# A change to a kernel

A Trainium2 kernel in raw Bass. Each change is traced through the code before it is run; then its result is given, and at the end why.

## The inputs

From the reference program:

~~~python
kernel_name = 'mk_seq_postln_d1_jaxref_r8_41af75'
~~~

The reference program's inputs, by name, type and shape:

~~~text
L0_attn_hidden_states: float32 [8, 512, 128]
L0_attn_W_in: float32 [512, 128]
L0_attn_conv_w: float32 [256, 4]
L0_attn_conv_b: float32 [256]
L0_attn_log_dt: float32 [256]
L0_attn_log_A_real: float32 [256, 8]
L0_attn_A_imag: float32 [256, 8]
L0_attn_C_re: float32 [256, 8]
L0_attn_C_im: float32 [256, 8]
L0_attn_D: float32 [256]
L0_attn_W_out: float32 [128, 256]
L0_ffn_gate_w: float32 [8, 128]
L0_ffn_gate_b: float32 [8]
L0_ffn_expert_bias: float32 [8]
L0_ffn_w1: float32 [8, 128, 512]
L0_ffn_b1: float32 [8, 512]
L0_ffn_w2: float32 [8, 512, 128]
L0_ffn_b2: float32 [8, 128]
~~~

## The kernel

This version passes the check below. Parts that the changes do not touch are left out, as marked.

~~~python
import math
from contextlib import ExitStack
import numpy as np
import concourse.bass as bass
from concourse import mybir
F32 = mybir.dt.float32
I32 = mybir.dt.int32
U32 = mybir.dt.uint32
ALU = mybir.AluOpType
ACT = mybir.ActivationFunctionType
AX = mybir.AxisListType
P = 128
BATCH, SEQ, DM = 8, 512, 128
CHAN, STATES, TAPS = 256, 8, 4
EXPERTS, DFF = 8, 512
TOKENS = BATCH * SEQ
CHUNK = P
CHUNKS = SEQ // CHUNK
TILES = TOKENS // P
PAIRS = TILES // 2
GH = 8
STRIPS, STRIP = 4, 32
PAIR = GH // STRIPS
GROUPS = CHAN // GH
LAGS = CHUNKS - 1
SCOLS = LAGS * BATCH
KLEN = CHUNK + 1
KROW = 2 * CHUNK
BLOCKS = TILES + EXPERTS - 1
# ... lines 30 to 34 left out
FILLS = (5, 5, 5, 4)
KINDS = EXPERTS + 1
# ... lines 37 to 43 left out
ROW = DM + 4
TOKEN_COL = DM
NO_TOKEN = 1 << 17
FCH = DFF // P
EPS = 1e-5
MAGIC = float(1.5 * 2 ** 23)
# ... lines 50 to 59 stand in the diff
FIRST = 2 * GH
EARLY = 14
UP_BANKS, SLOT_BANKS, DOWN_BANKS = (0, 1, 4, 5), (2, 3), (6, 7)
AHEAD = 2
HT_LEAD, F1_LEAD = 3, 2
ROWS_RING, OUT_RING, STAGE_RING, DEEP = 12, 12, 4, 4
X1_RING = 8
assert EARLY_BLOCKS == ROWS_RING and BLOCKS == 3 * ROWS_RING + 3
def wait_past(engine, semaphore, count):
    if not isinstance(count, int) or count > 0:
        engine.wait_ge(semaphore, count)
def wait_apart(engine, semaphore, count):
    if not isinstance(count, int) or count > 0:
        engine.wait_ge(semaphore, count)
# ... lines 74 to 82 stand in the diff
    with ctx:
        def sb(name, shape, dt=F32):
            return ctx.enter_context(nc.sbuf_tensor(name, shape, dt))
        def sem(name):
# ... lines 87 to 99 stand in the diff
        Ctab = CR[:, :].rearrange("p (g j) -> p g j", g=GROUPS)
# ... lines 101 to 106 stand in the diff
        decay = RE[:, 0:3 * 2048].rearrange("p (m c) -> p m c", m=LAGS)
        XT = sb("XT", [P, A_BATCH, XPAD + SEQ])
        Win = sb("Win", [P, 2 * CHAN])
# ... lines 110 to 116 stand in the diff
        prm = EN[:, 2816:2976].rearrange("p (i g) -> p i g", i=5)
        sm = EN[:, 2048:2816].rearrange("p (i g) -> p i g", i=24)
        smt = EN[:, 3584:3584 + 2 * GROUPS].rearrange("p (i g) -> p i g", i=2)
        quarter = sb("quarter", [P, 1])
        tau = sb("tau", [P, LAGS])
        jrow = EN[:, 2976:2976 + KLEN]
        phase = sb("phase", [P, 1])
# ... lines 124 to 134 stand in the diff
        Wo = Wx[:, :, :].rearrange("p t c -> p (t c)")[:, 0:2 * (DM + EXPERTS)].rearrange("p (j c) -> p j c", j=2)
        gwT = sb("gwT", [P, EXPERTS])
        gbias = sb("gbias", [P, 3, EXPERTS])
        XG = EN[:, 2816:3328].rearrange("p (k h t) -> p k h t", k=2, h=GH)
        YT = EN[:, 3328:3840].rearrange("p (k c) -> p k c", k=2)
        GT = RW[:, 0:2048].rearrange("p (s k c) -> p s k c", s=2, k=4)
# ... lines 141 to 146 left out
        ssq = sb("ssq", [P, 2, 4])
        sd = sb("sd", [P, 2, 4])
        rs = sb("rs", [P, 2, 4])
        LG = EN[:, 3712:3744].rearrange("p (k e) -> p k e", k=4)
        first = EN[:, 3744:3776].rearrange("p (k e) -> p k e", k=4)
        top = EN[:, 3776:3784].rearrange("p (i k) -> p i k", i=2)
        def late(at, shape, dt=F32):
# ... lines 154 to 159 left out
        brow = EN[:, 2200:2200 + BLOCKS + 1]
        row_steps = EN[:, 2240:2240 + (BLOCKS + 1) * KINDS].rearrange("p (b e) -> p b e", e=KINDS)
        back = EN[:, 2608:2608 + KINDS]
        base = EN[:, 2624:2624 + KINDS]
# ... lines 164 to 183 left out
        WS = stage_home[:, 0:STAGE_RING * DFF].rearrange("p (s c) -> p s c", s=STAGE_RING)
        HT = stage_home[:, 2048:2048 + DEEP * DFF].rearrange("p (s c) -> p s c", s=DEEP)
# ... lines 186 to 201 left out
        s_gwp = sem("gate_weights_centred")
        s_gw = sem("gate_weights_copied")
# ... lines 204 to 210 left out
        s_const = sem("constants_ready")
        s_pstep = sem("pool_step")
# ... lines 213 to 230 left out
        s_sel = sem("selectors_ready")
        s_kp = sem("kernel_rows_summed")
        s_kx = sem("kernel_rows_ready")
        s_kd = sem("kernel_rows_stored")
# ... lines 235 to 237 left out
        s_zlast = sem("last_gates_projected")
        s_silu = sem("silu_table_loaded")
# ... lines 240 to 247 stand in the diff
        s_bw = sem("state_turns_step")
        s_bs = sem("state_sines_ready")
        s_ba = sem("state_turns_absolute")
        s_be = sem("state_decay_ready")
        s_t = [sem(f"toeplitz_loaded{k}") for k in range(T_SLOTS)]
        s_bc = sem("group_tables_ready")
        s_s = sem("states_summed")
        s_v = sem("states_ready")
        s_y = sem("group_done")
        s_yc = sem("mixer_output_copied")
# ... lines 258 to 268 left out
        s_fill = sem("slots_emptied")
# ... lines 270 to 300 left out
        LOG_DT, LOG_A, A_IM, C_RE, C_IM = range(5)
# ... lines 302 to 330 left out
        def _(sp):
# ... lines 332 to 352 left out
            for b in range(A_BATCH, BATCH):
                turns = FILLS[b - A_BATCH]
                sp.wait_ge(s_a, (b - A_BATCH) * 2 + 2)
                load_batch(sp, b)
                sp.dma_start(rows_of[:, filled:filled + turns, :],
# ... lines 358 to 379 stand in the diff
            for n in range(QUADS - A_BATCH):
                sp.wait_ge(s_o, n * 4 + 4)
                load_batch(sp, n)
            last_row = EMPTY_ROW
            def load_slots(n, row):
# ... lines 385 to 388 left out
                sp.dma_start(XS[:, slot, :], slots_dram[bass.ds(row, P), :]).then_inc(s_xs[slot], 16)
# ... lines 390 to 400 left out
            for g in range(4, BLOCKS, 4):
                if g == EARLY_BLOCKS:
                    sp.wait_ge(s_be2, 2)
                    sp.wait_ge(s_first, 2)
                    for n in range(EARLY_QUADS, QUADS):
                        sp.wait_ge(s_sc[(n + A_BATCH) % BATCH], 64)
                rows = table_values(sp, first_row, g, last_row)
                experts = table_values(sp, bexp, g, EXPERTS - 1)
                for k in range(min(4, BLOCKS - g)):
                    load_slots(g + k, rows[k])
                    stage_weights(sp, g + k, experts[k])
            for k in range(OUT_RING):
                sp.wait_ge(s_out[k], 16 * ((BLOCKS - 1 - k) // OUT_RING + 1))
# ... lines 414 to 424 stand in the diff
            nc.gpsimd.memset(empties.rearrange("p (n c) -> p n c", c=ROW)[:, :, TOKEN_COL].bitcast(U32), NO_TOKEN)\
              .then_inc(s_empty, 1)
            nc.gpsimd.affine_select(out=mask16[:, :], in_=mask16[:, :], compare_op=ALU.is_ge, fill=0.0, base=0,
                                    pattern=[[-STRIP // 2, 2], [-STRIP, STRIPS], [-STATES, PAIR]], channel_multiplier=1).then_inc(s_pstep, 1)
            pool.wait_ge(s_pstep, 3)
            nc.gpsimd.affine_select(out=mask16[:, :], in_=mask16[:, :], compare_op=ALU.is_ge, fill=0.0, base=STATES - 1,
                                    pattern=[[STRIP // 2, 2], [STRIP, STRIPS], [STATES, PAIR]], channel_multiplier=-1).then_inc(s_pstep, 1)
            pool.wait_ge(s_pstep, 4)
            nc.gpsimd.tensor_tensor(mask8[:, :], mask16[:, 0:GH], mask16[:, GH:2 * GH], ALU.add).then_inc(s_const, 1)
            nc.gpsimd.memset(Sel, 0.0).then_inc(s_sel0, 1)
            nc.gpsimd.memset(Kx[:, :, :], 0.0).then_inc(s_const, 1)
            nc.gpsimd.memset(ident[:, :], 1.0)
            nc.gpsimd.memset(epscol[:, :], EPS)
            nc.gpsimd.memset(quarter[:, :], QUARTER).then_inc(s_pstep, 1)
            pool.wait_ge(s_pstep, 5)
            nc.gpsimd.affine_select(out=ident[:, :], in_=ident[:, :], compare_op=ALU.is_equal, fill=0.0, base=0,
                                    pattern=[[-1, P]], channel_multiplier=1).then_inc(s_const, 1)
            def group_tables(r, k):
# ... lines 443 to 453 stand in the diff
            def up_or_down(view, first_up, step_up, first_down, step_down):
                pairs = view.rearrange("p (q r) -> p r q", r=2)
                for r, at, step in ((0, first_up, step_up), (1, first_down, step_down)):
                    nc.gpsimd.iota(pairs[:, r, :], [[step, EXPERTS // 2]], base=at, channel_multiplier=0,
                                   allow_small_or_imprecise_dtypes=True)
            up_or_down(ebase, 0, REGION, 1 - REGION, -REGION)
            up_or_down(free_row, 0, REGION, 1 - REGION, -REGION)
            up_or_down(base[:, 0:EXPERTS], 0, REGION, REGION - P, REGION)
            up_or_down(back[:, 0:EXPERTS], -P, 0, P, 0)
            nc.gpsimd.memset(base[:, EXPERTS:], float(EMPTY_ROW))
            nc.gpsimd.memset(back[:, EXPERTS:], 0.0)
            nc.gpsimd.memset(row_steps[:, :, EXPERTS:], 0.0)
            for r, step in ((0, P), (1, -P)):
                nc.gpsimd.iota(row_steps[:, :, 0:EXPERTS].rearrange("p b (q r) -> p r b q", r=2)[:, r, :, :],
# ... lines 468 to 473 stand in the diff
            for k in range(2):
                group_tables(0, k)
            with pool.Fori(1, GROUPS // 2) as r:
# ... lines 477 to 479 left out
            def apart(columns):
                pauses[0] += 1
                nc.gpsimd.memset(pause[:, 0:columns], 0.0).then_inc(s_pause, 1)
# ... lines 483 to 491 left out
            def store(n):
# ... lines 493 to 496 left out
                pool.indirect_dma_start(
                    out_rows, bass.IndirectOffsetOnAxis(XS[:, n % ROWS_RING, TOKEN_COL:TOKEN_COL + 1].bitcast(U32), 0),
                    F[:, slot, :], None, bounds_check=TOKENS - 1, oob_is_err=False).then_inc(s_out[slot], 16)
            nc.gpsimd.memset(before, 0.0).then_inc(s_cconst, 1)
# ... lines 501 to 507 stand in the diff
            nc.gpsimd.memset(carry.rearrange("p (e k) -> p e k", e=EXPERTS)[:, :, 0], 0.0).then_inc(s_oc, 1)
            nc.gpsimd.memset(cnt[:, 5, EXPERTS:], 0.0)
            nc.gpsimd.memset(cnt[:, 1, EXPERTS:], MANY)
            nc.gpsimd.memset(x1_tokens[:, :, TOKEN_COL + 1:], 0.0)
            nc.gpsimd.iota(x1_tokens[:, :, TOKEN_COL].bitcast(U32), [[P, TILES]], base=0, channel_multiplier=1)\
# ... lines 513 to 526 left out
            for n in range(BLOCKS):
                store(n)
        @block.scalar
        def _(act):
            act.dma_start(Win[:, :], w_in_t).then_inc(s_win, 16)
# ... lines 532 to 538 stand in the diff
            act.wait_ge(s_ang, 1)
            nc.scalar.activation(smt[:, :, :], smt[:, :, :], ACT.Sin, scale=TWO_PI).then_inc(s_sin1, 1)
            def c_decay(groups):
                for g in groups:
                    last = nc.scalar.activation(Ctab[:, g, :], jrow[:, :], ACT.Exp, scale=sm[:, AR, g:g + 1])
                last.then_inc(s_ce, 1)
# ... lines 545 to 547 left out
            nc.scalar.activation(sm[:, PHI, :], sm[:, RAT, :], ACT.Arctan).then_inc(s_atan, 1)
            nc.scalar.activation(sm[:, T4, :], sm[:, T3, :], ACT.Sqrt).then_inc(s_hyp, 1)
# ... lines 550 to 572 left out
            def c_sines(half):
                part = turnsC[:, half * 16:half * 16 + 16, :].rearrange("p g j -> p (g j)")
                act.wait_ge(s_ct, half + 1)
                nc.scalar.activation(part, part, ACT.Sin, scale=TWO_PI).then_inc(s_cs, 1)
            def c_turns(half):
                act.wait_ge(s_phi, 1)
                for g in range(half * 16, half * 16 + 16):
                    last = nc.scalar.activation(turnsC[:, g, :], jrow[:, :], ACT.Identity, scale=sm[:, TURNS, g:g + 1],
# ... lines 581 to 606 left out
            keep_z(3, 1)
            act.wait_ge(s_bw, LAGS * 6)
# ... lines 609 to 628 stand in the diff
            act.wait_ge(s_xb, PAIRS)
            group_input(0, 1)
            act.wait_ge(s_silu, 1)
            act.wait_ge(s_z, PAIRS)
            def gate_silu(r):
                part = Z[:, bass.ds(r * 2 * GH, 2 * GH), :].rearrange("p c t -> p (c t)")
# ... lines 635 to 644 stand in the diff
            for k in range(2):
                group_product(GROUPS // 2 - 1, k)
            def copy_gated(s):
                at = quad_of(s, 0)
                if at:
                    n, slot, batch = at
                    wait_past(act, s_o, n * 4 - 4)
                    for j in range(2 if n else 1):
                        act.wait_ge(s_tp, n * 4 + (j * 2 + 2))
                        nc.scalar.activation(GT[:, slot, j * 2:j * 2 + 2, :].rearrange("p k c -> p (k c)"), bank[j],
                                             ACT.Copy).then_inc(s_gt, 1)
# ... lines 656 to 721 left out
        def _(dve):
            steps = [0]
            def done(instruction):
                steps[0] += 1
                instruction.then_inc(s_vstep, 1)
                dve.wait_ge(s_vstep, steps[0])
            tt = nc.vector.tensor_tensor
            ts = nc.vector.tensor_scalar
            stt = nc.vector.scalar_tensor_tensor
# ... lines 731 to 738 stand in the diff
            done(stt(v(AI), v(DT), TURN, prm[:, A_IM, :], ALU.mult, ALU.mult))
            nc.vector.tensor_copy(v(TURNS), v(AI)).then_inc(s_dec, 2)
            done(ts(smt[:, 1, :], v(AI), 0.5, None, ALU.mult))
            done(nc.vector.tensor_copy(smt[:, 0, :], v(AI)))
            done(ts(sm[:, T1:T1 + 2, :], smt[:, :, :], MAGIC, MAGIC, ALU.add, ALU.subtract))
            tt(smt[:, :, :], smt[:, :, :], sm[:, T1:T1 + 2, :], ALU.subtract).then_inc(s_ang, 1)
            dve.wait_ge(s_win, 16)
            dve.wait_ge(s_cwb, 2)
            for j in range(2):
                tt(Wx[:, j * 2:j * 2 + 2, :], Win[:, 0:CHAN].unsqueeze(1).to_broadcast([P, 2, CHAN]),
                   bank[6 + j][:, :].rearrange("p (t c) -> p t c", t=2), ALU.mult).then_inc(s_wx, 1)
# ... lines 750 to 756 left out
            def state_turns(i, step):
                lag = tau[:, LAG_ORDER[i] - 1:LAG_ORDER[i]]
                for half in range(2):
                    row = turns_row[:, half * 1024:half * 1024 + 1024].rearrange("p (s q) -> p s q", s=2)
                    part = Btab[:, LAG_ORDER[i] - 1, half * 2:half * 2 + 2, :, :, :].rearrange("p s r n g -> p s r (n g)")
                    cosine, sine = part[:, :, 0, :], part[:, :, 1, :]
                    if step:
                        dve.wait_ge(s_bw, i * 6 + ((step - 1) * 2 + half + 1))
                    if step == 0:
                        ts(cosine, row, lag, MAGIC, ALU.mult, ALU.add).then_inc(s_bw, 1)
                    elif step == 1:
                        ts(cosine, cosine, MAGIC, None, ALU.subtract).then_inc(s_bw, 1)
                    elif step == 2:
                        stt(sine, row, lag, cosine, ALU.mult, ALU.subtract).then_inc(s_bw, 1)
                    else:
                        stt(cosine, sine, -1.0, sine, ALU.mult, ALU.max).then_inc(s_bt, 1)
            dve.wait_ge(s_cb, 16)
# ... lines 774 to 779 stand in the diff
            done(nc.vector.reciprocal(v(T2), v(T1)))
            done(stt(v(EM1), v(TH), 2.0, v(T2), ALU.mult, ALU.mult))
            done(ts(v(ER), v(EM1), 1.0, None, ALU.add))
            dve.wait_ge(s_sin1, 1)
            done(stt(v(CM1), smt[:, 1, :], -2.0, smt[:, 1, :], ALU.mult, ALU.mult))
# ... lines 785 to 827 left out
            dve.wait_ge(s_const, 1)
            ts(v(PHI), v(PHI), phase[:, :], None, ALU.add).then_inc(s_phi, 1)
# ... lines 830 to 838 stand in the diff
                part, whole = turnsC[:, half * 16:half * 16 + 16, :], wholeC
                done(ts(whole, part, MAGIC, MAGIC, ALU.add, ALU.subtract))
                tt(part, part, whole, ALU.subtract).then_inc(s_ct, 1)
            def c_table(half):
                part = slice(half * 16, half * 16 + 16)
                dve.wait_ge(s_ce, 2)
                dve.wait_ge(s_cs, half + 1)
                tt(Ctab[:, part, :], Ctab[:, part, :], turnsC[:, part, :], ALU.mult).then_inc(s_c, 1)
# ... lines 847 to 873 left out
            bias(3, 0)
            dve.wait_ge(s_const, 2)
# ... lines 876 to 885 stand in the diff
            for at, signal in ((slice(0, FIRST), s_xfirst), (slice(FIRST, CHAN), s_xb)):
                tt(x_pairs[:, at, 1, :, BATCH - 1:].rearrange("p c j b -> p j (c b)"),
                   bank[X_BANKS[3]][:, :].rearrange("p (j c) -> p j c", j=2)[:, :, at],
                   cbias[:, at].unsqueeze(1).to_broadcast([P, 2, at.stop - at.start]), ALU.add).then_inc(signal, 1)
# ... lines 890 to 927 stand in the diff
                if at:
                    n, slot, batch = at
                    dve.wait_ge(s_sd, n + 1)
                    nc.vector.reciprocal(rs[:, slot, :], sd[:, slot, :]).then_inc(s_rs, 1)
# ... lines 932 to 983 left out
            def kinds_of(at, end):
                count = end - at
                shape = [P, count, KINDS]
# ... lines 987 to 998 left out
            def experts_of_blocks(at, end):
                count, each_kind, each_block, over, under, rows = kinds_of(at, end)
# ... lines 1001 to 1007 left out
            def rows_of_kinds(at, end):
                count, each_kind, each_block, over, under, rows = kinds_of(at, end)
                tt(c(4), c(4) if at else c(3), back, ALU.mult)
                done(tt(under, under, over, ALU.subtract))
                done(tt(c(4), c(4), base, ALU.add))
            def rows_of_blocks(at, end):
                count, each_kind, each_block, over, under, rows = kinds_of(at, end)
                done(tt(rows, row_steps[:, 0:count, :], each_kind(c(4)), ALU.add))
                done(tt(rows, rows, under, ALU.mult))
# ... lines 1017 to 1023 stand in the diff
            nc.vector.memset(rs[:, 0, :], 1.0).then_inc(s_f1, F1_LEAD)
            dve.wait_ge(s_f1, F1_LEAD)
            ts(full_from[:, 0, :], ebase, 1.0 / P, 0.5 - 0.5 / P, ALU.mult, ALU.add)
            done(ts(full_from[:, 1, :], ebase, 1.0 / P, 0.5 - 0.5 / P - (P - 1.0) / P, ALU.mult, ALU.add))
            dve.wait_ge(s_tp, 4)
            nc.vector.tensor_copy(GT[:, 0, 2:4, :].rearrange("p k c -> p (k c)"), bank[1]).then_inc(s_gt, 1)
# ... lines 1030 to 1046 left out
            def scales_of(n):
                last = min(n + 1, BLOCKS - 1)
                part = slice(n % DEEP, last % DEEP + 1)
# ... lines 1050 to 1092 left out
        def _(pe):
# ... lines 1094 to 1098 left out
            def project(i, k):
# ... lines 1100 to 1107 left out
                def project_x(j):
                    chunk = k % 2 * 2 + j
                    for tap in range(TAPS):
                        at = chunk * CHUNK + tap
                        last = mm(bank[X_BANKS[k]][:, j * CHAN:(j + 1) * CHAN], XT[:, slot, at:at + CHUNK], Wx[:, tap, :],
# ... lines 1113 to 1116 left out
                if n < PAIRS - 1:
                    for j in range(2):
                        last = project_x(j)
                        if n >= 2:
                            last = project_z(j)
# ... lines 1122 to 1132 left out
            for j in range(2):
                mm(bank[6 + j][:, :], one_row[:, :], cw_row[:, j * 512:j * 512 + 512], start=True, stop=True).then_inc(s_cwb, 1)
# ... lines 1135 to 1140 left out
            pe.wait_ge(s_pad, 1)
            steps = [(i, k) for i in range(4) for k in range(4)]
# ... lines 1143 to 1218 stand in the diff
                    n, slot, batch = at
                    for k in range(4):
                        wait_past(pe, s_gt, n * 2 + (k // 2 - 1))
                        for j in range(2):
                            at = (k % 2) * 256 + j * P
                            last = nc.tensor.transpose(bank[k // 2][:, at:at + P], X[:, j * P:j * P + P, batch + k * BATCH],
                                                       ident[:, :])
                        last.then_inc(s_tp, 1)
            def output_projection(s):
                at = quad_of(s, 1)
                if at:
# ... lines 1230 to 1234 left out
                    for k in range(4):
# ... lines 1236 to 1238 left out
                        for j in range(2):
                            last = mm(projected(slot, k), GT[:, slot, k, j * P:j * P + P], Wo[:, j, :], start=False,
                                      stop=(j == 1))
                        last.then_inc(s_o, 1)
            def count(s):
# ... lines 1244 to 1316 left out
def kernel(**inputs):
# ... lines 1318 to 1322 left out
    def by_group(x):
        return x.reshape((GH, GROUPS) + x.shape[1:]).swapaxes(0, 1).reshape(x.shape)
# ... lines 1325 to 1329 left out
    laid = {
        "hidden_t": hidden.transpose(2, 0, 1),
        "w_in_t": _np.concatenate([by_group(w_in[:CHAN]), by_group(w_in[CHAN:])]).T,
        "conv_w": by_group(a["L0_attn_conv_w"]).T,
        "conv_b": by_group(a["L0_attn_conv_b"])[None],
# ... lines 1335 to 1341 stand in the diff
        "expert_bias": a["L0_ffn_expert_bias"][None],
        "w1": a["L0_ffn_w1"],
        "b1": a["L0_ffn_b1"].reshape(EXPERTS, FCH, P).transpose(2, 0, 1).reshape(P, EXPERTS * FCH),
        "w2": a["L0_ffn_w2"].reshape(EXPERTS, FCH, P, DM).transpose(2, 0, 1, 3).reshape(P, EXPERTS * FCH * DM),
        "b2": a["L0_ffn_b2"].reshape(1, EXPERTS * DM),
# ... lines 1347 to 1352 left out
        args.append(nc.dram_tensor(name, x.shape, _mybir.dt.from_np(x.dtype), kind="ExternalInput").ap())
# ... lines 1354 to 1357 left out
~~~

## The check

Each version is built for the chip and then run in the instruction-level simulator with its race detector on. The run must end, and the outputs must be finite and agree with the reference within bounds. A version can fail by a data race, a semaphore race, a deadlock, NaN or inf, wrong values, a read of memory that it has not written, or a refusal by the build. The simulator fills memory that was never written with NaN and refuses most reads of bytes that still belong to an earlier tile.

## Change 1, to the kernel above

~~~diff
--- before.py
+++ after.py
@@ -50,10 +50,12 @@
 TWO_PI = 6.2831850
 QUARTER = float(math.pi / 2)
 TURN = float(1.0 / (2.0 * math.pi))
-T_SLOTS = 8
+T_SLOTS = 4
+T_HOMES = (1, 3, 0, 2)
+POOL_LAGS = 2
+HALF = P // 2
 LAG_ORDER = (3, 1, 2)
 X_BANKS, Z_BANKS = (4, 5, 0, 1), (2, 3, 6, 7)
-LEAD = 3
 WARMING = 3
 A_BATCH = 4
 XPAD = TAPS - 1
@@ -74,9 +76,10 @@
         engine.nop(nofuse=True)
 def build(nc, hidden_t, w_in_t, conv_w, conv_b, states, d_skip, w_out, gate_w_t,
           gate_b, expert_bias, w1, b1, w2, b2, out):
-    kext = nc.dram_tensor("kernel_rows", [CHAN, KROW], F32).ap()
+    kext = nc.dram_tensor("kernel_rows", [P, KROW, 2], F32).ap()
     rows_dram = nc.dram_tensor("decay_and_turns", [2, P * GROUPS], F32).ap()
-    toeplitz = bass.AP(kext.tensor, 0, [[1, P], [KROW, CHAN], [1, CHUNK]])
+    def toeplitz(pair, first, columns):
+        return bass.AP(kext.tensor, pair * GH * KROW * 2 + first * 2, [[2, HALF], [KROW * 2, GH], [1, 2 * columns]])
     slots_dram = nc.dram_tensor("dispatched_rows", [SLOT_ROWS, ROW], F32).ap()
     out_rows = out.rearrange("b l d -> (b l) d")
     ctx = ExitStack()
@@ -87,13 +90,13 @@
             return ctx.enter_context(nc.semaphore(name))
         banks = ctx.enter_context(nc.psum_tensor("banks", [P, 8 * 512], F32))
         bank = [banks[:, i * 512:(i + 1) * 512] for i in range(8)]
-        def backwards(i, at, count):
-            return bass.AP(banks[:, :].tensor, i * 512 + at, [[8 * 512, P], [CHUNK, count], [-1, CHUNK]])
+        def both_backwards(k):
+            return bass.AP(banks[:, :].tensor, k * 512 + CHUNK - 1, [[8 * 512, P], [2 * 512, 2], [-1, CHUNK]])
         X = sb("X", [P, CHAN, TILES])
         Z = sb("Z", [P, CHAN, TILES])
         BR = sb("BR", [P, 3 * 4096])
         CR = sb("CR", [P, GROUPS * KLEN])
-        TR = sb("TR", [P, T_SLOTS * GH * CHUNK])
+        TR = sb("TR", [P, T_SLOTS * GH * 2 * CHUNK])
         RE = sb("RE", [P, 4096 + 3840])
         RW, EN = RE[:, 0:4096], RE[:, 4096:]
         Btab = BR[:, :].rearrange("p (m s r n g) -> p m s r n g", m=3, s=STRIPS, r=2, g=GROUPS)
@@ -101,6 +104,7 @@
         turnsC = BR[:, 0:GROUPS * KLEN].rearrange("p (g j) -> p g j", g=GROUPS)
         wholeC = BR[:, GROUPS * KLEN:GROUPS * KLEN + 16 * KLEN].rearrange("p (g j) -> p g j", g=16)
         Tring = TR[:, :].rearrange("p (s h u) -> p s h u", s=T_SLOTS, h=GH)
+        Tpairs = TR[:, :].rearrange("p (s h u j) -> p s h u j", s=T_SLOTS, h=GH, j=2)
         Sel = TR[:, 0:1024].rearrange("p (g c) -> p g c", g=GROUPS)
         decay_row = RW[:, 0:2048]
         turns_row = RW[:, 2048:4096]
@@ -110,7 +114,7 @@
         Wx = sb("Wx", [P, TAPS, CHAN])
         cbias = sb("cbias", [P, CHAN])
         BC = Wx[:, :, :].rearrange("p t c -> p (t c)").rearrange("p (k m c) -> p k m c", k=2, m=4)
-        V = Win[:, 0:2 * GH * SCOLS].rearrange("p (k h c) -> p k h c", k=2, h=GH)
+        V = Win[:, 0:2 * PAIR * TILES].rearrange("p (k h c) -> p k h c", k=2, h=PAIR)
         empties = TR[:, 1024:1024 + FILL_ROWS * ROW]
         cw_row = TR[0:1, 5120:5120 + TAPS * CHAN]
         one_row = TR[0:1, 6144:6144 + P]
@@ -124,11 +128,12 @@
         epscol = sb("epscol", [P, 1])
         mask16 = sb("mask16", [P, 2 * GH])
         mask8 = sb("mask8", [P, GH])
-        Kx = TR[:, 4096:4096 + 2 * KROW].rearrange("p (j c) -> p j c", j=2)
+        maskp = sb("maskp", [P, PAIR])
+        Kx = TR[:, 4096:4096 + 2 * KROW].rearrange("p (c j) -> p c j", j=2)
         dskip = sb("dskip", [P, 2])
         ident = sb("ident", [P, P])
         LATE = 2048 + 384
-        before = Win[:, 2 * GH * SCOLS:]
+        before = Win[:, 3 * P:]
         ones = EN[:, 2048:2176]
         w_out_d = cbias[:, :]
         centre = sb("centre", [P, DM + EXPERTS])
@@ -240,8 +245,9 @@
         s_xg = sem("group_input_ready")
         s_tm = sem("toeplitz_multiplied")
         s_yt = sem("product_copied")
-        s_yt0 = sem("first_product_zeroed")
-        s_cc = sem("output_table_ready")
+        s_ap = sem("states_applied")
+        s_tz = sem("toeplitz_zeroed")
+        s_bl = sem("last_lag_table_ready")
         s_zs = sem("gates_ready")
         s_z = sem("z_ready")
         s_bt = sem("state_turns_ready")
@@ -358,22 +364,21 @@
                              empties.unsqueeze(1).to_broadcast([P, turns, FILL_ROWS * ROW])).then_inc(s_fill, 16)
                 filled += turns
             sp.wait_ge(s_kx, 3)
-            sp.dma_start(kext.rearrange("(j p) c -> p j c", p=P), Kx[:, :, :]).then_inc(s_kd, 16)
+            sp.dma_start(kext, Kx[:, :, :]).then_inc(s_kd, 16)
             sp.wait_ge(s_kd, 16)
             sp.wait_ge(s_fill, 16 * len(FILLS))
-            def load_toeplitz(r, k):
-                group = r * T_SLOTS + k
-                if not isinstance(r, int):
-                    sp.wait_ge(s_tm, group - (T_SLOTS - 1))
-                sp.dma_start(Tring[:, k, :, :], toeplitz[:, bass.ds(group * GH, GH), :]).then_inc(s_t[k], 16)
-            for k in range(T_SLOTS):
-                load_toeplitz(0, k)
+            def load_toeplitz(pair):
+                slot, home = pair % T_SLOTS, T_HOMES[pair % T_SLOTS]
+                wait_past(sp, s_tm, (pair - T_SLOTS) * 2 + 2)
+                sp.dma_start(Tring[0:HALF, home, :, :], toeplitz(pair, 0, CHUNK)).then_inc(s_t[slot], 16)
+                sp.dma_start(Tring[HALF:, home, :, 0:CHUNK], toeplitz(pair, HALF, HALF)).then_inc(s_t[slot], 16)
+            for pair in range(T_SLOTS):
+                load_toeplitz(pair)
             sp.wait_ge(s_xb, PAIRS)
             sp.dma_start(w_out_d, w_out).then_inc(s_wo, 16)
-            with sp.Fori(1, GROUPS // T_SLOTS) as r:
-                for k in range(T_SLOTS):
-                    load_toeplitz(r, k)
-            sp.wait_ge(s_y, GROUPS + 1)
+            for pair in range(T_SLOTS, GROUPS // 2):
+                load_toeplitz(pair)
+            sp.wait_ge(s_y, GROUPS)
             sp.dma_start(B1, b1).then_inc(s_b1, 16)
             sp.dma_start(W2.rearrange("p e q -> p (e q)"), w2).then_inc(s_ew, 16)
             sp.dma_start(B2.rearrange("p e d -> p (e d)"), b2.to_broadcast([P, EXPERTS * DM])).then_inc(s_ew, 16)
@@ -414,11 +419,10 @@
         @block.gpsimd
         def _(pool):
             nc.gpsimd.memset(XT[:, :, 0:XPAD], 0.0).then_inc(s_pad, 1)
-            nc.gpsimd.iota(jrow[:, :], [[1, KLEN]], base=0, channel_multiplier=0, allow_small_or_imprecise_dtypes=True)
+            nc.gpsimd.iota(jrow[:, :], [[-1, KLEN]], base=CHUNK, channel_multiplier=0, allow_small_or_imprecise_dtypes=True)
             nc.gpsimd.iota(tau[:, :], [[CHUNK, LAGS]], base=CHUNK - 1, channel_multiplier=-1,
                            allow_small_or_imprecise_dtypes=True)\
               .then_inc(s_pad, 1)
-            nc.gpsimd.memset(YT[:, 1, 64:], 0.0).then_inc(s_yt0, 1)
             nc.gpsimd.memset(mask16[:, :], 1.0).then_inc(s_pstep, 1)
             nc.gpsimd.memset(empties, 0.0).then_inc(s_pstep, 1)
             pool.wait_ge(s_pstep, 2)
@@ -443,11 +447,18 @@
                 g = r * 2 + k
                 wait_apart(pool, s_s, g - 1)
                 one = bass.ds(g, 1)
-                falls = decay.rearrange("p m (s n g) -> p (m s) n g", s=STRIPS, g=GROUPS)[:, :, :, one].rearrange("p m n g -> p m (n g)")
+                falls = decay[:, 0:POOL_LAGS, :].rearrange("p m (s n g) -> p (m s) n g", s=STRIPS, g=GROUPS)[:, :, :, one]\
+                             .rearrange("p m n g -> p m (n g)")
                 nc.gpsimd.tensor_tensor(
-                    BC[:, k, 0:LAGS, :].rearrange("p m (s r n) -> p (m s) r n", s=STRIPS, r=2),
-                    Btab[:, :, :, :, :, one].rearrange("p m s r n g -> p (m s) r (n g)"),
-                    falls.unsqueeze(2).to_broadcast([P, LAGS * STRIPS, 2, PAIR * STATES]), ALU.mult).then_inc(s_bc, 1)
+                    BC[:, k, 0:POOL_LAGS, :].rearrange("p m (s r n) -> p (m s) r n", s=STRIPS, r=2),
+                    Btab[:, 0:POOL_LAGS, :, :, :, one].rearrange("p m s r n g -> p (m s) r (n g)"),
+                    falls.unsqueeze(2).to_broadcast([P, POOL_LAGS * STRIPS, 2, PAIR * STATES]), ALU.mult).then_inc(s_bc, 1)
+            def zero_corner(home):
+                nc.gpsimd.memset(Tring[HALF:, home, :, CHUNK:], 0.0).then_inc(s_tz, 1)
+            pool.wait_ge(s_const, 3)
+            for slot in range(2):
+                zero_corner(T_HOMES[slot])
+            pool.wait_ge(s_tz, 2)
             pool.wait_ge(s_c, 2)
             nc.gpsimd.memset(ones, 1.0)
             nc.gpsimd.iota(erow, [[-1, EXPERTS]], base=EXPERTS, channel_multiplier=0, allow_small_or_imprecise_dtypes=True)
@@ -468,6 +479,11 @@
                                [[step, BLOCKS + 1], [0, EXPERTS // 2]], base=0, channel_multiplier=0,
                                allow_small_or_imprecise_dtypes=True)
             nc.gpsimd.iota(brow, [[1, BLOCKS + 1]], base=0, channel_multiplier=0, allow_small_or_imprecise_dtypes=True)
+            pool.wait_ge(s_kd, 16)
+            pool.wait_ge(s_fill, 16 * len(FILLS))
+            for slot in range(2, T_SLOTS):
+                zero_corner(T_HOMES[slot])
+            pool.wait_ge(s_tz, T_SLOTS)
             pool.wait_ge(s_a, PAIRS)
             pool.wait_ge(s_bs, LAGS * 2)
             pool.wait_ge(s_be, LAGS)
@@ -501,7 +517,7 @@
             pool.wait_ge(s_cconst, 1)
             nc.gpsimd.affine_select(out=before, in_=before, compare_op=ALU.is_gt, fill=-1.0, base=0, pattern=[[1, P]],
                                     channel_multiplier=-1).then_inc(s_cconst, 1)
-            pool.wait_ge(s_yc, GROUPS + LEAD)
+            pool.wait_ge(s_yc, GROUPS)
             nc.gpsimd.memset(OH[:, :, :, 4], 0.0)
             nc.gpsimd.memset(carry, 1.0).then_inc(s_oc, 1)
             pool.wait_ge(s_oc, 1)
@@ -532,7 +548,7 @@
             for b in range(2):
                 load_batch(act, b)
             act.wait_ge(s_params, 16)
-            nc.scalar.activation(sm[:, DT, :], prm[:, LOG_DT, :], ACT.Exp).then_inc(s_yt, LEAD)
+            nc.scalar.activation(sm[:, DT, :], prm[:, LOG_DT, :], ACT.Exp)
             nc.scalar.activation(sm[:, EA, :], prm[:, LOG_A, :], ACT.Exp).then_inc(s_exp1, 1)
             act.wait_ge(s_dec, 1)
             nc.scalar.activation(sm[:, TH, :], sm[:, AR, :], ACT.Tanh, scale=0.5).then_inc(s_tanh, 1)
@@ -609,20 +625,17 @@
             for lag in (1, 0):
                 state_decay(lag)
             nc.scalar.activation(ssq[:, 0, 0:1], epscol[:, :], ACT.Silu).then_inc(s_silu, 1)
-            nc.scalar.activation(ssq[:, 1, 0:1], epscol[:, :], ACT.Copy).then_inc(s_cc, LEAD)
             keep_z(3, 2)
             def group_input(r, k):
                 g = r * 2 + k
-                wait_past(act, s_s, g - 1)
+                wait_past(act, s_tm, g - 1)
                 nc.scalar.activation(XG[:, k, :, :], X[:, bass.ds(g * GH, GH), :], ACT.Silu).then_inc(s_xg, 1)
             def group_product(r, k):
                 g = r * 2 + k
-                wait_past(act, s_y, g)
-                nc.scalar.activation(BC[:, k, LAGS, :], Ctab[:, bass.ds(g, 1), 1:KLEN].rearrange("p g j -> p (g j)"),
-                                     ACT.Copy).then_inc(s_cc, 1)
-                act.wait_ge(s_tm, g + 1)
-                later_first = backwards(k, CHUNK - 1, 2)
-                nc.scalar.activation(YT[:, k, :].rearrange("p (j u) -> p j u", j=2), later_first, ACT.Copy).then_inc(s_yt, 1)
+                act.wait_ge(s_ap, g + 1)
+                wait_past(act, s_y, g - 1)
+                nc.scalar.activation(YT[:, k, :].rearrange("p (j u) -> p j u", j=2), both_backwards(k), ACT.Copy)\
+                  .then_inc(s_yt, 1)
             act.wait_ge(s_xfirst, 1)
             group_input(0, 0)
             keep_z(3, 3)
@@ -635,10 +648,11 @@
                 nc.scalar.activation(part, part, ACT.Silu).then_inc(s_zs, 1)
             def groups_and_gate(r):
                 for k in range(2):
+                    group_input(r + 1, k)
                     group_product(r, k)
-                    group_input(r + 1, k)
                 gate_silu(r + 1)
             gate_silu(0)
+            act.wait_ge(s_s, 1)
             groups_and_gate(0)
             with act.Fori(1, GROUPS // 2 - 1) as r:
                 groups_and_gate(r)
@@ -731,8 +745,6 @@
             v = lambda i: sm[:, i, :]
             nc.vector.memset(Wx[:, 0, :], 0.0).then_inc(s_warm, 1)
             nc.vector.memset(one_row[:, :], 1.0).then_inc(s_one, 1)
-            nc.vector.memset(rs[:, 0, :], 1.0).then_inc(s_v, LEAD)
-            nc.vector.memset(rs[:, 1, :], 1.0).then_inc(s_yc, LEAD)
             dve.wait_ge(s_exp1, 1)
             dve.wait_ge(s_params, 16)
             done(stt(v(AR), v(DT), -1.0, v(EA), ALU.mult, ALU.mult))
@@ -774,6 +786,7 @@
             dve.wait_ge(s_const, 1)
             done(nc.vector.tensor_reduce(phase[:, :], mask16[:, GH:2 * GH], AX.X, ALU.add))
             done(ts(phase[:, :], phase[:, :], 0.25, 0.25, ALU.mult, ALU.add))
+            done(nc.vector.tensor_reduce(maskp[:, :], mask8[:, :].rearrange("p (s h) -> p h s", h=PAIR), AX.X, ALU.add))
             dve.wait_ge(s_ang, 1)
             dve.wait_ge(s_tanh, 1)
             done(ts(v(T1), v(TH), -1.0, 1.0, ALU.mult, ALU.add))
@@ -830,9 +843,13 @@
             dve.wait_ge(s_hyp, 1)
             done(tt(v(AMP), v(T4), v(DEN), ALU.mult))
             dve.wait_ge(s_sel0, 1)
-            at = bass.AP(TR[:, :].tensor, 0, [[T_SLOTS * GH * CHUNK, P], [4 * 32, GROUPS // 4], [32 + GH, 4], [1, GH]])
-            tt(at, v(AMP).rearrange("p (a b) -> p a b", b=4).unsqueeze(3).to_broadcast([P, GROUPS // 4, 4, GH]),
-               mask16[:, 0:GH].unsqueeze(1).unsqueeze(1).to_broadcast([P, GROUPS // 4, 4, GH]), ALU.mult).then_inc(s_sel, 1)
+            amplitudes = v(AMP).rearrange("p (a b j) -> p a b j", b=4, j=2)
+            shape = [P, GROUPS // 8, 4, GH]
+            for j in range(2):
+                at = bass.AP(TR[:, :].tensor, j * STRIP, [[T_SLOTS * GH * 2 * CHUNK, P], [8 * STRIP, GROUPS // 8],
+                                                          [2 * STRIP + GH, 4], [1, GH]])
+                tt(at, amplitudes[:, :, :, j].unsqueeze(3).to_broadcast(shape),
+                   mask16[:, 0:GH].unsqueeze(1).unsqueeze(1).to_broadcast(shape), ALU.mult).then_inc(s_sel, 1)
             def c_fraction(half):
                 dve.wait_ge(s_cl, half + 1)
                 wait_past(dve, s_ct, half)
@@ -876,10 +893,9 @@
             dve.wait_ge(s_late, 64)
             dve.wait_ge(s_kp, 1)
             for j in range(2):
-                nc.vector.tensor_copy(Kx[:, j:j + 1, 0:CHUNK], backwards(j, CHUNK - 1, 1))\
-                  .then_inc(s_kx, 1)
+                nc.vector.tensor_copy(Kx[:, 0:CHUNK, j], bank[j][:, 0:CHUNK]).then_inc(s_kx, 1)
             dve.wait_ge(s_kx, 2)
-            tt(Kx[:, :, CHUNK - 1], Kx[:, :, CHUNK - 1], dskip[:, :], ALU.add).then_inc(s_kx, 1)
+            tt(Kx[:, CHUNK - 1, :], Kx[:, CHUNK - 1, :], dskip[:, :], ALU.add).then_inc(s_kx, 1)
             for k in range(1, 3):
                 bias(3, k)
             dve.wait_ge(s_a, PAIRS)
@@ -890,38 +906,57 @@
             def states(r, k):
                 g = r * 2 + k
                 dve.wait_ge(s_s, g + 1)
-                wait_past(dve, s_y, g)
-                shape = [P, STRIPS, PAIR, SCOLS]
-                stt(V[:, k, :, :].rearrange("p (s h) c -> p s h c", s=STRIPS),
-                    bank[6 + k][:, 0:PAIR * SCOLS].rearrange("p (h c) -> p h c", h=PAIR).unsqueeze(1).to_broadcast(shape),
-                    sm[:, AMP, bass.ds(g, 1)],
-                    mask8[:, :].rearrange("p (s h) -> p s h", s=STRIPS).unsqueeze(3).to_broadcast(shape), ALU.mult, ALU.mult)\
+                wait_past(dve, s_ap, g - 1)
+                stt(V[:, k, :, BATCH:], bank[6 + k][:, 0:PAIR * SCOLS].rearrange("p (h c) -> p h c", h=PAIR),
+                    sm[:, AMP, bass.ds(g, 1)], maskp[:, :].unsqueeze(2).to_broadcast([P, PAIR, SCOLS]), ALU.mult, ALU.mult)\
                     .then_inc(s_v, 1)
+            def last_lag(r, k):
+                g = r * 2 + k
+                wait_past(dve, s_s, g - 1)
+                one = bass.ds(g, 1)
+                falls = decay[:, POOL_LAGS, :].rearrange("p (s n g) -> p s n g", s=STRIPS, g=GROUPS)[:, :, :, one]\
+                             .rearrange("p s n g -> p s (n g)")
+                tt(BC[:, k, POOL_LAGS, :].rearrange("p (s r n) -> p s r n", s=STRIPS, r=2),
+                   Btab[:, POOL_LAGS, :, :, :, one].rearrange("p s r n g -> p s r (n g)"),
+                   falls.unsqueeze(2).to_broadcast([P, STRIPS, 2, PAIR * STATES]), ALU.mult).then_inc(s_bl, 1)
             def output(r, k):
                 g = r * 2 + k
                 group = X[:, bass.ds(g * GH, GH), :]
                 gates = Z[:, bass.ds(g * GH, GH), :].rearrange("p h t -> p (h t)").rearrange("p (t h) -> p h t", h=GH)
                 dve.wait_ge(s_zs, r + 1)
-                dve.wait_ge(s_y, g + 2)
+                dve.wait_ge(s_y, g + 1)
                 tt(group, bank[4 + k][:, 0:GH * TILES].rearrange("p (h t) -> p h t", h=GH), gates, ALU.mult).then_inc(s_yc, 1)
+            dve.wait_ge(s_bs, LAGS * 2)
+            dve.wait_ge(s_be, LAGS)
+            for k in range(2):
+                last_lag(0, k)
             dve.wait_ge(s_a, PAIRS)
             dve.wait_ge(s_const, 3)
             dve.wait_ge(s_late, 64)
             ts(centre[:, 0:DM], ident[:, :], 1.0 / DM, None, ALU.subtract).then_inc(s_ctr, 1)
             tt(gbias[:, 2, :], gbias[:, 0, :], gbias[:, 1, :], ALU.add).then_inc(s_ctr, 1)
+            nc.vector.memset(V[:, :, :, 0:BATCH], 0.0)
+            def group_turn(r, k, tables):
+                states(r, k)
+                if tables:
+                    last_lag(r + 1, k)
+                if k:
+                    output(r, 0)
+                else:
+                    output(r - 1, 1)
             states(0, 0)
-            states(0, 1)
-            output(0, 0)
-            with dve.Fori(1, GROUPS // 2) as r:
-                states(r, 0)
-                output(r - 1, 1)
-                states(r, 1)
-                output(r, 0)
+            last_lag(1, 0)
+            group_turn(0, 1, True)
+            with dve.Fori(1, GROUPS // 2 - 1) as r:
+                for k in range(2):
+                    group_turn(r, k, True)
+            for k in range(2):
+                group_turn(GROUPS // 2 - 1, k, False)
             dve.wait_ge(s_gwp, 1)
-            nc.vector.tensor_copy(centre[:, DM:], bank[2][:, 0:EXPERTS]).then_inc(s_gw, 1)
+            nc.vector.tensor_copy(centre[:, DM:], bank[6][:, 0:EXPERTS]).then_inc(s_gw, 1)
             output(GROUPS // 2 - 1, 1)
             dve.wait_ge(s_wop, 1)
-            nc.vector.tensor_copy(Wo.rearrange("p j c -> p (j c)"), bank[3][:, 0:2 * (DM + EXPERTS)])\
+            nc.vector.tensor_copy(Wo.rearrange("p j c -> p (j c)"), bank[7][:, 0:2 * (DM + EXPERTS)])\
               .then_inc(s_wox, 1)
             def scale(s):
                 at = quad_of(s, 1)
@@ -1017,7 +1052,7 @@
                 done(nc.vector.tensor_reduce(bstart[:, 0:count], rows, AX.X, ALU.add))
                 nc.vector.tensor_copy(first_row[:, at:end], bstart[:, 0:count]).then_inc(s_first, 1)
                 dve.wait_ge(s_first, 2 if at else 1)
-            dve.wait_ge(s_yc, GROUPS + LEAD)
+            dve.wait_ge(s_yc, GROUPS)
             dve.wait_ge(s_cconst, 2)
             dve.wait_ge(s_oc, 2)
             dve.wait_ge(s_rconst, 1)
@@ -1143,76 +1178,83 @@
             for i, k in steps[:13]:
                 project(i, k)
             pe.wait_ge(s_xb, 12)
-            pe.wait_ge(s_sel, 1)
+            pe.wait_ge(s_sel, 2)
             pe.wait_ge(s_c, 2)
             for q in range(4):
                 for strip in range(4):
                     for half in range(2):
-                        g = half * 16 + strip * 4 + q
-                        last = mm(bank[half][strip * 32:strip * 32 + 32, 0:CHUNK], Sel[:, g, :], Ctab[:, g, 0:CHUNK],
+                        g = (strip * 4 + q) * 2 + half
+                        last = mm(bank[half][strip * 32:strip * 32 + 32, 0:CHUNK], Sel[:, g, :], Ctab[:, g, 1:KLEN],
                                   start=(q == 0), stop=(q == 3))
             last.then_inc(s_kp, 1)
             for i, k in steps[13:]:
                 project(i, k)
-            def sum_states(r, k):
-                g = r * T_SLOTS + k
-                s = bank[6 + k % 2]
-                xg = XG[:, k % 2, :, :]
-                out_s = s[:, 0:PAIR * SCOLS].rearrange("p (h c) -> p h c", h=PAIR)
+            def sum_states(g):
+                k = g % 2
+                xg = XG[:, k, :, :]
+                out_s = bank[6 + k][:, 0:PAIR * SCOLS].rearrange("p (h c) -> p h c", h=PAIR)
                 pe.wait_ge(s_xg, g + 1)
                 pe.wait_ge(s_bc, g + 1)
-                pe.wait_ge(s_v, g + (LEAD - 1))
+                pe.wait_ge(s_bl, g + 1)
+                wait_past(pe, s_v, g - 1)
                 for lag in range(LAGS):
                     cols = SCOLS - lag * BATCH
                     for strip in range(STRIPS):
                         at = slice(strip * STRIP, (strip + 1) * STRIP)
-                        last = mm(out_s[at, :, lag * BATCH:], BC[:, k % 2, lag, at],
+                        last = mm(out_s[at, :, lag * BATCH:], BC[:, k, lag, at],
                                   xg[:, strip * PAIR:(strip + 1) * PAIR, 0:cols], start=(lag == 0), stop=(lag == LAGS - 1))
                 last.then_inc(s_s, 1)
-            def convolve(r, k):
-                g = r * T_SLOTS + k
-                yt = bank[k % 2]
-                xg = XG[:, k % 2, :, :]
+            def product_of(k, h):
+                part = h % 4 * TILES
+                return bank[k + h // 4 * 2][part:part + TILES, 0:CHUNK]
+            def convolve(g):
+                k, pair = g % 2, g // 2
+                slot = pair % T_SLOTS
                 pe.wait_ge(s_xg, g + 1)
-                pe.wait_ge(s_t[k], (r + 1) * 16)
-                pe.wait_ge(s_yt, g + (LEAD - 1))
+                if k == 0:
+                    pe.wait_ge(s_tz, min(pair, T_SLOTS - 1) + 1)
+                    pe.wait_ge(s_t[slot], (pair // T_SLOTS + 1) * 32)
+                wait_past(pe, s_yt, g - 1)
                 for h in range(GH):
-                    at, part = h // 4 * P, h % 4 * TILES
-                    last = mm(yt[part:part + TILES, at:at + P], xg[:, h, :], Tring[:, k, h, :], start=True, stop=True)
+                    last = mm(product_of(k, h), XG[:, k, h, :], Tpairs[:, T_HOMES[slot], h, :, k], start=True, stop=False)
                 last.then_inc(s_tm, 1)
-            def finish(r, k):
-                g, slot = r * T_SLOTS + k, k % 2
-                y = bank[4 + slot]
-                pe.wait_ge(s_yt, g + (LEAD + 1))
-                pe.wait_ge(s_yc, g + (LEAD - 1))
+            def apply_states(g):
+                k = g % 2
+                pe.wait_ge(s_v, g + 1)
+                for h in range(GH):
+                    at = slice(h // PAIR * STRIP, (h // PAIR + 1) * STRIP)
+                    last = mm(product_of(k, h), V[at, k, h % PAIR, :], Ctab[at, g, 0:CHUNK], start=False, stop=True)
+                last.then_inc(s_ap, 1)
+            def turn_back(g):
+                k = g % 2
+                pe.wait_ge(s_yt, g + 1)
+                wait_past(pe, s_yc, g - 1)
                 for j in range(2):
-                    mm(y[:, j * P:(j + 1) * P], YT[:, slot, j * P:(j + 1) * P], ident[:, :], start=(j == 0), stop=False,
-                       is_transpose=True)
-                pe.wait_ge(s_v, g + (LEAD + 1))
-                pe.wait_ge(s_cc, g + (LEAD + 1))
-                mm(y[:, 0:GH * TILES].rearrange("p (h t) -> p h t", h=GH)[:, :, BATCH:], BC[:, slot, LAGS, :],
-                   V[:, slot, :, :], start=False, stop=True).then_inc(s_y, 1)
+                    last = nc.tensor.transpose(bank[4 + k][:, j * P:(j + 1) * P], YT[:, k, j * P:(j + 1) * P], ident[:, :])
+                last.then_inc(s_y, 1)
             pe.wait_ge(s_xb, PAIRS - 1)
             pe.wait_ge(s_z, PAIRS - 1)
             pe.wait_ge(s_kx, 2)
             pe.wait_ge(s_const, 3)
-            pe.wait_ge(s_yt0, 1)
-            with pe.Fori(0, GROUPS // T_SLOTS) as r:
-                for k in range(T_SLOTS):
-                    convolve(r, k)
-                    sum_states(r, k)
-                    finish(r, k - 1)
+            convolve(0)
+            sum_states(0)
+            apply_states(0)
+            for g in range(1, GROUPS):
+                sum_states(g)
+                convolve(g)
+                turn_back(g - 1)
+                apply_states(g)
             pe.wait_ge(s_ctr, 2)
             pe.wait_ge(s_late, 64)
-            mm(bank[2][:, 0:EXPERTS], centre[:, 0:DM], gwT[:, :], start=True, stop=True).then_inc(s_gwp, 1)
-            finish(GROUPS // T_SLOTS - 1, T_SLOTS - 1)
+            mm(bank[6][:, 0:EXPERTS], centre[:, 0:DM], gwT[:, :], start=True, stop=True).then_inc(s_gwp, 1)
+            turn_back(GROUPS - 1)
             pe.wait_ge(s_gw, 1)
             pe.wait_ge(s_wo, 16)
             for j in range(2):
-                last = mm(bank[3][:, j * (DM + EXPERTS):(j + 1) * (DM + EXPERTS)], w_out_d[:, j * P:j * P + P], centre[:, :],
+                last = mm(bank[7][:, j * (DM + EXPERTS):(j + 1) * (DM + EXPERTS)], w_out_d[:, j * P:j * P + P], centre[:, :],
                           start=True, stop=True)
             last.then_inc(s_wop, 1)
-            pe.wait_ge(s_yc, GROUPS + LEAD)
+            pe.wait_ge(s_yc, GROUPS)
             def transpose_gated(s):
                 at = quad_of(s, 0)
                 if at:
@@ -1335,7 +1377,7 @@
         "states": _np.stack([by_state(x) for x in (
             _np.broadcast_to(a["L0_attn_log_dt"][:, None], (CHAN, STATES)), a["L0_attn_log_A_real"],
             a["L0_attn_A_imag"], a["L0_attn_C_re"], a["L0_attn_C_im"])], axis=1),
-        "d_skip": by_group(a["L0_attn_D"]).reshape(2, P).T,
+        "d_skip": by_group(a["L0_attn_D"]).reshape(GROUPS // 2, 2, GH).transpose(0, 2, 1).reshape(P, 2),
         "w_out": by_group(a["L0_attn_W_out"].T).T,
         "gate_w_t": a["L0_ffn_gate_w"].T,
         "gate_b": a["L0_ffn_gate_b"][None],
~~~

### Trace

1. Hunks in order.
- Constants: `T_SLOTS` 8→4, `T_HOMES`, `POOL_LAGS`, `HALF`; `LEAD` removed.
- `kext` becomes [P, KROW, 2]; `toeplitz(pair, first, columns)`.
- `both_backwards(k)` reads banks k and k+2; TR stays 8192 columns; `Tpairs` view.
- V shrinks to `Win[:, 0:128]`; `before` moves to `Win[:, 384:]`; `maskp` new; Kx interleaved.
- Semaphores `s_yt0`, `s_cc` out; `s_ap`, `s_tz`, `s_bl` in.
- SP: two DMAs per pair into `Tring[home]`; `s_y` wait is GROUPS.
- Pool: `jrow` descends; YT memset removed; tables for lags 0-1 only; `zero_corner`.
- ACT: pre-increments removed; `group_input` waits `s_tm`, `group_product` waits `s_ap`, `s_y`; order swapped; one `s_s` wait.
- DVE: `maskp`, new Sel layout, Kx copy, `states`, `last_lag`, `output`, memset of V; banks 2,3→6,7.
- PE: `convolve` (start), `apply_states` (accumulate), `turn_back`; late matmuls in banks 6,7.
- Host: `d_skip` layout.

2. TR homes, 2048 columns each. Home 0 (0-2047) holds Sel and the start of `empties`; home 2 (4096-6143) holds Kx (4096-4607) and `cw_row` (5120-6143); home 3 starts with `one_row` on partition 0; home 1 is 2048-4095. The first corners, homes 1 and 3, write partitions 64-127, columns 128-255 of each h. `one_row` is partition 0 only. Do they hit `empties`, from column 1024, still read by the fill DMAs? `FILL_ROWS` is left out; `FILLS` sums to 19 turns; the extent cannot be formed. Homes 0 and 2 wait `s_kd` 16 and `s_fill` 64; `s_kd` follows `s_kx` 3, which follows `s_kp`, so the Sel reads are finished.

3. Toeplitz loads. Rows 0-63: source offset up to 2·63+255 = 381 < 512 per kext row. Rows 64-127: offset 128+2·63+127 = 381, 128 columns; the remaining 128 are the zeroed corner (they correspond to c ≥ 128, zero in Kx from the Pool memset). Each pair adds 32 to `s_t[slot]`; PE waits (pair//4+1)·32, the full count of both. Reload of pair 4 waits `s_tm` ≥ 2, pair 15 waits ≥ 24: convolve of groups 22, 23 (pair 11, same slot) done. `s_tz`: Pool waits for 2 before issuing the last two; PE waits 1, 2, 3, 4 for pairs 0-3, all increments from one engine. These close.

4. XG reuse. `group_input` for g overwrites `XG[:, k]`, read by convolve(g-2) and sum_states(g-2). It waits only `s_tm` ≥ g-1. For g-2 ≥ 1 PE issues `sum_states(g)` before `convolve(g)`, and the Trainium skill, TensorE page, states that matmuls start and end in program order, so the `s_tm` increment covers both. For g-2 = 0 the order is convolve then sum_states; `act.wait_ge(s_s, 1)` before `groups_and_gate(0)` covers it.

5. Deadlock run. PE: convolve(0), sum(0), apply(0) needs `s_v` 1 from states(0,0), which needs `s_s` 1. sum(1) needs `s_bl` 2, given by the two opening `last_lag(0,k)`. ACT: input(2) needs `s_tm` 1, product(0) `s_ap` 1, input(3) `s_tm` 2, product(1) `s_ap` 2. PE turn_back(0) needs `s_yt` 1, available; apply(1) needs `s_v` 2. DVE: states(1), last_lag(3), output(0) needs `s_y` 1 and `s_zs` 1. sum(2) needs `s_xg` 3, `s_bl` 3, `s_v` 1; convolve(2) `s_yt` 1; turn_back(1) `s_yt` 2. Last trips: `s_bl` reaches 32 at r = 14, `s_y` and `s_yc` reach 32. No cycle.

6. V and BC. `memset(V[:, :, :, 0:BATCH], 0.0)` carries no increment; PE reads it after `s_v` 1 from the later `states(0,0)` on the same strict-FIFO engine. Rewrites of V wait `s_ap` ≥ g-1. `last_lag` waits `s_s` ≥ g-1 before rewriting `BC[:, k, 2]`; Pool keeps the same wait for lags 0-1. `maskp` is written under `done` after `s_const` 1. The memset follows `s_a` PAIRS, after the readers of Win in the columns of V.

7. Banks 6 and 7 at the end. The `gwT` matmul writes bank 6; its last reader, states of g = 30, precedes `s_v` 31, waited on by apply(30). Bank 7 is written after `s_gw`, and apply(31) waited `s_v` 32. The two j matmuls both start, at disjoint columns 0-135 and 136-271, with nothing accumulating later. Closed.

8. Accumulation bits. `product_of(k, h)` is bank k + (h//4)·2, partitions (h%4)·32 onward, columns 0-127. For k = 0: h 0-3 fill four quadrants of bank 0, h 4-7 four quadrants of bank 2. Each `start=True` clears only its own bank × quadrant, and what stands between uses other banks: for g = 0 sum_states, banks 6, 7, for later groups turn_back, banks 4, 5. `apply_states` finds its bits set and adds. ACT reads banks k, k+2 after `s_ap` ≥ g+1; convolve(g+2) waits `s_yt` ≥ g+1.

9. Row tiles in `apply_states`. `at = slice(h // PAIR * STRIP, ...)` with PAIR = 2 gives both operands, `V[at, k, h % PAIR, :]` and `Ctab[at, g, 0:CHUNK]`, K = 32 partitions:
- h 0,1: rows 0-31, bank k, quadrants 0,1.
- h 2,3: rows 32-63, bank k, quadrants 2,3.
- h 4,5: rows 64-95, bank k+2, quadrants 0,1.
- h 6,7: rows 96-127, bank k+2, quadrants 2,3.
Do two row tiles write one bank at once? h 1 and h 2 are back to back, row tiles 0 and 32, both into bank k, with no wait: the only wait, `pe.wait_ge(s_v, g + 1)`, stands before the loop, the only increment after it. The Trainium skill, TensorE page, says such tiles run concurrently, starting about 4 ns apart. The Trainium skill, PSUM page, quotes the vendor rule that different column tiles may share a bank but different row tiles may not access one bank at the same time, and software must synchronise them. Its measured collision is for the same bank × quadrant, and here the quadrants differ; the vendor rule, though, is per bank and no line orders the pair. The old code used one full-K matmul here, so the access is new. It first arises in apply_states(0), in bank 0 and again in bank 2.

10. Values, briefly. `jrow` runs 128…0; `Ctab[:, g, 1:KLEN]` gives 127…0, so the straight copy matches the former reversed one, and `0:CHUNK` gives 128…1 in the reversed product order that `both_backwards` undoes. Sel column for g = 8a+2b+j is 32g+8b; PE's g = (strip·4+q)·2+half lands on partition pair·8+h of bank `half`, matching kext rows and `d_skip`. No mismatch found.

11. Weighing. Counts, buffer reuse and values close; the extent of `empties` rests on an unseen constant. The unordered row-tile pair of step 9 occurs on every schedule at the first group, before any output. It would escape only if the conflict is judged per quadrant rather than per bank. The forecast is a PSUM bank conflict in `apply_states`.

Verdict before the run: it fails with a data race (chance of passing: 42 in 100).

### Result

The version failed with a data race.

~~~text
RaceCondition: Serialization hazard (Pool instruction with Q7 core 4 writing SBUF partitions 64-79 then Pool instruction with Q7 core 0 writing SBUF partitions 64-79): the earlier instruction is Pool instruction #38 and engine Pool is only synchronized with Pool instructions through #22 when the current instruction issues; two Q7 cores both reading, or both writing, the same 16 SBUF partitions at the same time can corrupt data and hang the Pool engine (seen on trn2 hardware). Make the Pool engine wait for the earlier instruction's completion before it issues the current one.
Earlier instruction:
I-918 :  PL Iota out=[dt.float32@RE_set+6296:[[7936, 128], [1, 40]]] pattern=[[1, 40]] base=0 channel_multiplier=0 
Current instruction:
I-921 :  PL Memset wait:S[slots_emptied]>=64 out=[dt.float32@TR_set+524416:[[8192, 64], [256, 8], [1, 128]]] mode=Const constant=0  update:S[toeplitz_zeroed]++1
~~~

## Trying a fix

The message says Pool instruction #38, the `brow` iota over 128 partitions, may still be running when the memset that waits for `slots_emptied` issues; Pool has waited only through #22. `zero_corner` writes `Tring[HALF:, ...]`, and cores are counted from the operand's start partition, so core 0 serves partitions 64-79, where core 4 serves them for the iota. The change placed the second pair of `zero_corner` calls after `ones`, `erow`, the row tables and `brow`; the waits before it, `s_kd` and `s_fill`, count DMAs. The first pair is safe behind `s_const` 3, and both pairs are followed by an `s_tz` wait. This repair makes Pool wait for its own latest instruction, `brow`. A separate semaphore leaves the counts of `s_tz` and `s_pstep` alone.

~~~diff
--- before.py
+++ after.py
@@ -248,4 +248,5 @@
         s_ap = sem("states_applied")
         s_tz = sem("toeplitz_zeroed")
+        s_brow_done = sem("block_row_written")
         s_bl = sem("last_lag_table_ready")
         s_zs = sem("gates_ready")
@@ -479,5 +480,7 @@
                                [[step, BLOCKS + 1], [0, EXPERTS // 2]], base=0, channel_multiplier=0,
                                allow_small_or_imprecise_dtypes=True)
-            nc.gpsimd.iota(brow, [[1, BLOCKS + 1]], base=0, channel_multiplier=0, allow_small_or_imprecise_dtypes=True)
+            nc.gpsimd.iota(brow, [[1, BLOCKS + 1]], base=0, channel_multiplier=0, allow_small_or_imprecise_dtypes=True)\
+              .then_inc(s_brow_done, 1)
+            pool.wait_ge(s_brow_done, 1)
             pool.wait_ge(s_kd, 16)
             pool.wait_ge(s_fill, 16 * len(FILLS))
~~~

The wait on `brow` covers every earlier Pool instruction, since each core takes its share in order, so the shifted memsets start with no core busy. The iota depends on nothing later, so no cycle arises. One semaphore is added, likely inside the 256 on the core, of which some are reserved. The remaining risk is a second fault in the group loop, which the first run likely never completed: the row tiles of `apply_states`. Chance of passing: 78 in 100.

The patched version passed the check.

The passing run confirms that waiting for `brow` removes the report and that no later fault stops this version; it was not run on a chip. The patch cures the fault and gives up no part of the change: the added wait stands directly before the waits and memsets that need that order. The forecast's remark on the semaphore total is a guess at left-out lines. No other printed place needs mending.

## Why change 1 failed

The deciding rule comes from the message: two Q7 cores must not both read, or both write, the same 16 partitions at one time, even where, as here, the two tensors differ. The Trainium skill, GPSIMD page, warns that consecutive Pool instructions are no barrier between cores. Before the change no partition-64 memset stood behind these full-width iotas. The message reports corruption and hangs seen on trn2.

The trace in hindsight. The data race was forecast from a wrong cause. Steps 9 and 11 decided it, blaming row tiles that share a bank in `apply_states`. The first run stopped on Pool before any `apply_states`: its `s_v` needs `s_s`, which needs the later `s_bc`. The patched version leaves that loop as it was and passed, so the check does not report the pair. `sum_states` already wrote one bank from four column tiles, each in its own quadrant, in the version before the change, but with operands over all 128 partitions, so step 9's "the access is new" and "It first arises in apply_states(0)" hold for the row tiles. The pair's safety on a chip is not run.

Step 1 is wrong in one point: `before` does not move, since 2·GH·SCOLS = 2·8·24 was already 384 = 3·P. Steps 2 and 3 examined `zero_corner` for shared bytes and `s_tz` counts, and never looked at the neighbouring `iota(brow, ...)`. Step 2 noted partitions 64-127 but not what that start means for the Q7 cores. It left the extent of `empties` open on the left-out `FILL_ROWS`; the passing run reports nothing there. Step 6's "after the readers of Win" rested on left-out increments of `s_a`.

To carry over. When a change puts a Pool compute instruction behind others that start at a different partition, check whether different cores serve the same 16 partitions. Where both instructions write there, or both read there, Pool must wait for the earlier one's completion before it issues the later one, even where the tensors differ. A wait on a DMA's semaphore does not supply that order unless the DMA itself comes after the earlier instruction's completion.
